# A change to a kernel

A Trainium2 kernel in raw Bass. Each change is traced through the code before it is run; then its result is given, and at the end why.

## The inputs

From the reference program:

~~~python
kernel_name = 'mk_adaln_ffn_d1_seqx_r2_033c92'
~~~

The reference program's inputs, by name, type and shape:

~~~text
x: float32 [32, 128, 2048]
condB_codebook: float32 [32]
L0_cond_weight: float32 [2048, 2048]
L0_cond_scale_log: float32 [2048, 16, 1]
L0_cond_lora_A: float32 [64, 2048]
L0_cond_lora_B: float32 [2048, 64]
L0_ffn_W_base: float32 [2048, 2048]
L0_ffn_b_base: float32 [2048]
L0_ffn_A_w: float32 [16, 2048]
L0_ffn_B_w: float32 [2048, 16]
L0_ffn_router_w: float32 [8, 2048]
L0_ffn_cores: float32 [8, 16, 16]
~~~

## The kernel

This version passes the check below. Parts that the changes do not touch are left out, as marked.

~~~python
import numpy as np
from contextlib import ExitStack
import concourse.bass as bass
import concourse.mybir as mybir
F32 = mybir.dt.float32
F32R = mybir.dt.float32r
I32 = mybir.dt.int32
U8 = mybir.dt.uint8
ALU = mybir.AluOpType
ACT = mybir.ActivationFunctionType
AXX = mybir.AxisListType.X
D = 2048
H = D // 2
NB = 16
NQ = 2 * NB
NT = 32
NE = 8
NR = 16
XW = NE + NR
DX = D + XW
NC = 32
NJ = NC - 1
NP = 7
NV = NJ - NP
SPARE_AT = (0, 3, 6, 10, 13, 16, 19)
NORM_AT, SPLIT_EVERY = 8, 6
CUT = (0, 384, 768, 1152, 1664, DX)
NCH = 5
GROW = float(2.0 ** 100)
FULL = 255.0
GROUP = (4, 4, 4, 4)
NG = len(GROUP)
FIRST = tuple(sum(GROUP[:g]) for g in range(NG + 1))
GC_BEFORE = tuple(NCH * sum(n - 1 for n in GROUP[1:max(g, 1)]) for g in range(NG))
LAST = NG - 1
N0 = GROUP[0]
NMAX = max(GROUP)
LOOK0 = 1
UNTIL_TOKENS, UNTIL_WEIGHTS = (16, 24, 32), (0, 18, 26, 32)
RAW = 2 * NMAX + 3
HIGH = 2 * NMAX
NM = 3
NS = NB * NCH
RING = 6
AHEAD = 3
ACT_CHUNKS, DVE_CHUNKS = (0, 2), (1, 3, 4)
PER_SLOT = tuple(len(range(p, NT, 3)) for p in range(3))
PER_RING = tuple(len(range(r, NS, RING)) for r in range(RING))
HOME = (2, 2, 0, 0, 1, 1)
RELEASED = (NS - 4, NS - 2, NS)
QUAD = ((1, 4), (5, 4), (9, 4), (13, 3))
NDELTA = 16 * len(QUAD)
EARLY, NDS = 8, 3
UNITS = NDELTA + 4
COMPUTE = (
    "es", "bk", "lbh", "lbl", "lah", "lal", "pd", "dl", "wg", "n", "mk", "mp", "ac", "tm", "pp", "cl", "ws", "we", "wh", "wl",
    "row", "g0", "hi", "lo", "used", "gc", "gh", "gl", "xh", "xl", "mc", "ea", "ed",
    "bw0", "bshi", "bs", "cr0", "s1", "s0", "m4", "mf", "m5", "e4", "ef", "e5",
    "mx", "nm", "ex", "sm", "rc", "pr", "z", "pz", "zt", "pm", "mh", "ml",
)
LOADS = (
    "sl", "lb0", "lb1", "cb", "id", "la", "ds0", "ds1", "ds2", "dq0", "dq1", *(f"w{r}" for r in range(RAW)), "r0", "r1", "r2",
    *(f"k{r}" for r in range(RING)), "x0", "x1", "x2", "pi0", "pi1", "pi2", "po0", "po1", "po2", "os0", "os1", "os2",
    "bw", "bb", "cr",
)
def group_of(b):
    return next(g for g in range(NG) if FIRST[g] <= b < FIRST[g + 1])
def startup():
    for q in range(2 * N0 + LOOK0):
        for j in range(NV):
            yield ("unit", q, j)
            if j == 7 and 0 < q <= 2 * N0:
                yield ("rows", q - 1)
            if j == 4 and 3 <= q <= 2 * N0 and q % 2:
                yield ("rows_out", (q - 3) // 2)
            if j == 12 and q == 2 * N0:
                yield ("x_first", 0)
        yield ("effect", q)
    yield ("rows_out", N0 - 1)
class Background:
    def __init__(self):
        self.q, self.j, self.split = 2 * N0 + LOOK0, 0, 2 * N0
    def level(self, consumed):
        yield ("unit", self.q, self.j)
        if self.j % SPLIT_EVERY == SPLIT_EVERY - 1 and (self.q, self.j) > LAST_DELTA:
            yield from self.splits(min(self.q, self.split + 1), consumed)
        self.j += 1
        if self.j == NV:
            yield ("effect", self.q)
            self.q, self.j = self.q + 1, 0
    def splits(self, until, consumed):
        while self.split < until and self.split - HIGH < consumed:
            yield ("split", self.split)
            self.split += 1
    def levels(self, until, share, consumed):
        left = NV * (until - self.q) - self.j
        for _ in range(max(0, left - int(self.total * (1 - share)))):
            yield from self.level(consumed)
    def begin(self, until):
        self.total = NV * (until - self.q) - self.j
def weights_of(g, back):
    until = UNTIL_WEIGHTS[g]
    back.begin(until)
    for s in range(NS):
        yield ("slot", g, s)
        if s % NB == NB - 1:
            yield ("chunk_out", g, s // NB)
        if s == NS - 10:
            yield ("x_first", g)
        yield from back.levels(until, min(1.0, (s + 1) / (NS - 6)), 2 * FIRST[g])
def tokens_of(g, back):
    until = UNTIL_TOKENS[g]
    back.begin(until)
    for t in range(NT):
        for c in range(NCH):
            yield ("chunk", g, t, c)
            yield from back.levels(until, min(1.0, (NCH * t + c + 1) / (NT * NCH - 10)), 2 * FIRST[g + 1])
    yield from back.splits(2 * FIRST[g + 2], 2 * FIRST[g + 1])
    yield ("close", g)
# ... lines 120 to 135 left out
def walk():
    yield from startup()
    back = Background()
    for g in range(NG):
        if g:
            yield from weights_of(g, back)
        if g < LAST:
            yield from tokens_of(g, back)
    yield from last_tokens()
class Room:
    def __init__(self, nc, ctx):
# ... lines 147 to 149 left out
        self.wr = [self.put(f"wr{r}", at, H) for r, at in enumerate(raw)]
# ... lines 151 to 153 left out
        self.lbh = self.put("lbh", at_wh, D, F32R)
        self.lb = self.put("lb", at_wh + 8192, D)
        self.lbl = self.put("lbl", at_wh + 8192, D, F32R)
        self.ds = [self.put(f"ds{k}", at_wh + 16384 + 4096 * k, H) for k in range(NDS)]
        self.la = self.put("la", at_wh + 28672, 640)
# ... lines 159 to 165 left out
        self.part = [self.put(f"part{p}", at, DX) for p, at in enumerate(at_p)]
# ... lines 167 to 172 left out
        self.dl = [self.take(f"dl{k}", H) for k in range(2)]
# ... lines 174 to 176 left out
        self.mk = [self.take(f"mk{k}", H, U8) for k in range(NM)]
        self.mp = [self.take(f"mp{k}", H, U8) for k in range(2)]
        at_las = self.top
        self.las = self.take("las", 768, F32R)
        self.sc = self.take("sc", NB * NB)
# ... lines 182 to 201 left out
        def bank(name, n=1):
            return ctx.enter_context(nc.psum_tensor(name, [128, n * 512], F32))[:]
        self.acc = bank("acc", 2)
        self.pd = bank("pd")
        self.m = [bank(f"m{c}") for c in range(NCH)]
        self.pz, self.pm, self.p5 = self.acc[:, 0:512], self.acc[:, 512:1024], self.pd
    def put(self, name, at, n, dtype=F32, rows=128):
        return self.nc.alloc_sbuf_tensor_at(name, [rows, n], dtype, offset=at)[:]
    def space(self, size):
        at = self.top
        self.top += -(-size // 32) * 32
        return at
    def take(self, name, n, dtype=F32):
        return self.put(name, self.space(n * (1 if dtype is U8 else 4)), n, dtype)
def grouped(t, a):
    return t.rearrange("p (a i) -> p a i", a=a)
def per_group(t, g0, n):
    return t[:, g0:g0 + n].unsqueeze(2).to_broadcast([128, n, 128])
def width(c):
    return CUT[c + 1] - CUT[c]
def cols(c):
    return slice(CUT[c], CUT[c + 1])
def k_landed(g, s):
    return 16 * ((g - 1) * PER_RING[s % RING] + s // RING + 1)
def slot_round(g, t):
    return 16 * (g * PER_SLOT[t % 3] + t // 3 + 1)
def wait_consumed(e, S, q):
    g = group_of(q // 2)
    if g == 0:
        e.wait_ge(S["row"], NB * (q // 2 + 1))
    else:
        e.wait_ge(S["used"], NS * g)
def wait_evacuated(e, S, g, t, c):
    if g == 0 and c in ACT_CHUNKS:
        e.wait_ge(S["ea"], len(ACT_CHUNKS) * t + ACT_CHUNKS.index(c) + 1)
    elif g == 0:
        e.wait_ge(S["ed"], len(DVE_CHUNKS) * t + DVE_CHUNKS.index(c) + 1)
    else:
        e.wait_ge(S["ed"], len(DVE_CHUNKS) * NT + NCH * NT * (g - 1) + NCH * t + c + 1)
def delta_places():
    late = [(0, j) for j in (6, 11, 16, 21)] + [(1, j) for j in range(4)]
    late += [(q, j) for q in range(2 * N0 - 2, 2 * N0 + 1) for j in range(3)][:8]
    late += [(q, j) for q in range(2 * N0 + 1, NQ) for j in range(1, NV, 3)]
    return dict(zip(late, range(EARLY, NDELTA)))
DELTA_AT = delta_places()
LAST_DELTA = max(DELTA_AT)
def unit_at(n):
    return n + (2 if n < EARLY else 4)
def narrow_at(h, r):
    return r + (EARLY + 2) * h
def raw_of(q):
    return q % RAW
def high_of(q):
    return q % HIGH
LOG2E, LN2H, LN2L = 1.4426950408889634, 0.693359375, -2.12194440054690581e-4
EXP = (1.0 / 40320, 1.0 / 5040, 1.0 / 720, 1.0 / 120, 1.0 / 24, 1.0 / 6, 0.5, 1.0, 1.0)
def scale_steps(e, R, S):
    s, kf, r, p2 = R.tmp[:, 0:256], R.tmp[:, 256:512], R.tmp[:, 512:768], R.tmp[:, 768:1024]
    k1, k2 = R.tmp[:, 1024:1280].bitcast(I32), R.tmp[:, 1280:1536].bitcast(I32)
    es = S["es"]
    e.wait_ge(S["sl"], 16)
    yield e.tensor_scalar(s, R.sc, 100.0, -110.0, ALU.min, ALU.max).then_inc(es, 1)
    e.wait_ge(es, 1)
    yield e.tensor_scalar(k2, s, LOG2E, None, ALU.mult).then_inc(es, 1)
    e.wait_ge(es, 2)
    yield e.tensor_copy(kf, k2).then_inc(es, 1)
    e.wait_ge(es, 3)
    yield e.scalar_tensor_tensor(r, kf, -LN2H, s, ALU.mult, ALU.add).then_inc(es, 1)
    e.wait_ge(es, 4)
    yield e.scalar_tensor_tensor(r, kf, -LN2L, r, ALU.mult, ALU.add).then_inc(es, 1)
    e.wait_ge(es, 5)
    yield e.tensor_scalar(p2, r, EXP[0], EXP[1], ALU.mult, ALU.add).then_inc(es, 1)
    e.wait_ge(es, 6)
    yield e.tensor_tensor(p2, p2, r, ALU.mult).then_inc(es, 1)
    for n, c in enumerate(EXP[2:-1]):
        e.wait_ge(es, 7 + n)
        yield e.scalar_tensor_tensor(p2, p2, c, r, ALU.add, ALU.mult).then_inc(es, 1)
    e.wait_ge(es, 13)
    yield e.tensor_scalar(p2, p2, EXP[-1], None, ALU.add).then_inc(es, 1)
    e.wait_ge(es, 14)
    yield e.tensor_scalar(k1, k2, 1, None, ALU.arith_shift_right).then_inc(es, 1)
    e.wait_ge(es, 15)
    yield e.tensor_tensor(k2, k2, k1, ALU.subtract).then_inc(es, 1)
    for n, k in enumerate((k1, k2)):
        e.wait_ge(es, 16 + 2 * n)
        yield e.tensor_scalar(k, k, 127.0, None, ALU.add).then_inc(es, 1)
        e.wait_ge(es, 17 + 2 * n)
        yield e.tensor_scalar(k, k, 23, None, ALU.logical_shift_left).then_inc(es, 1)
    e.wait_ge(es, 20)
    yield e.tensor_tensor(p2, p2, R.tmp[:, 1024:1280], ALU.mult).then_inc(es, 1)
    e.wait_ge(es, 21)
    yield e.tensor_tensor(R.sc, p2, R.tmp[:, 1280:1536], ALU.mult).then_inc(es, 1)
    e.wait_ge(es, 22)
    yield e.reciprocal(R.rs[:, 0:NB], R.sc[:, 0:NB]).then_inc(es, 1)
    yield e.reciprocal(R.rs[:, NB:], R.sc[:, NB:]).then_inc(es, 1)
SCALE_FIRST, SCALE_READY = 23, 24
def book_steps(e, R, S):
    cb, cn, th, dj, sm, u = R.cb, R.cn, R.th, R.dj, R.sm, R.u
    bk = S["bk"]
    e.wait_ge(S["cb"], 16)
    yield e.tensor_scalar(cn, cb, -1.0, None, ALU.mult).then_inc(bk, 1)
    e.wait_ge(bk, 1)
    yield e.tensor_tensor(cn, cn, cb, ALU.max).then_inc(bk, 1)
    e.wait_ge(bk, 2)
    yield e.tensor_reduce(sm[:, 0:1], cn, AXX, ALU.max).then_inc(bk, 1)
    e.wait_ge(bk, 3)
    yield e.tensor_scalar(sm[:, 0:1], sm[:, 0:1], 1e-8, None, ALU.max).then_inc(bk, 1)
    e.wait_ge(bk, 4)
    yield e.reciprocal(sm[:, 1:2], sm[:, 0:1]).then_inc(bk, 1)
    e.wait_ge(bk, 5)
    yield e.tensor_scalar(cn, cb, sm[:, 1:2], None, ALU.mult).then_inc(bk, 1)
    e.wait_ge(bk, 6)
    yield e.tensor_tensor(th, cn[:, 0:NJ], cn[:, 1:NC], ALU.add).then_inc(bk, 1)
    e.wait_ge(bk, 7)
    yield e.tensor_scalar(th, th, 0.5, None, ALU.mult).then_inc(bk, 1)
    yield e.tensor_tensor(dj, cn[:, 1:NC], cn[:, 0:NJ], ALU.subtract).then_inc(bk, 1)
    e.wait_ge(bk, 9)
    yield e.tensor_scalar(dj, dj, 1.0 / FULL, None, ALU.mult).then_inc(bk, 1)
    yield e.memset(u[:, 0:1], -3e38).then_inc(bk, 1)
    yield e.memset(u[:, NC:NC + 1], 3e38).then_inc(bk, 1)
    for n, g in enumerate((16, 8, 4, 2, 1)):
        m = NC // (2 * g)
        e0, e1 = g, g + 2 * g * (m - 1) + 1
        e.wait_ge(bk, 12 + 2 * n)
        yield e.tensor_tensor(u[:, e0:e1:2 * g], th[:, e0 - 1:e1 - 1:2 * g], u[:, e0 - g:e1 - g:2 * g],
                              ALU.max).then_inc(bk, 1)
        e.wait_ge(bk, 13 + 2 * n)
        yield e.tensor_tensor(u[:, e0:e1:2 * g], u[:, e0:e1:2 * g], u[:, e0 + g:e1 + g:2 * g],
                              ALU.min).then_inc(bk, 1)
    e.wait_ge(bk, 22)
    yield e.tensor_scalar(R.bj, u[:, 1:NC], -GROW, None, ALU.mult).then_inc(bk, 1)
BOOK_READY = 23
def sync_program(e, R, S, io, part, delta, out):
    def raw(q):
        b, h = q // 2, q % 2
        if q >= RAW:
            wait_consumed(e, S, q - RAW)
        e.dma_start(R.wr[raw_of(q)], io["w"][b][:, h * H:(h + 1) * H]).then_inc(S[f"w{raw_of(q)}"], 16)
    def lora(Q):
        first, n = QUAD[Q]
        e.wait_ge(S["lal"], Q)
        e.dma_start(R.la[:, 0:128 * n], io["la"][:, 128 * first:128 * (first + n)]).then_inc(S["la"], 16)
    def delta_out(n):
        ot, p = n % 16, n // 2 % NDS
        first, many = QUAD[n // 16]
        e.wait_ge(S["dl"], unit_at(n) + 1)
        e.dma_start(delta[first:first + many, :, (ot - 1) * 128:(ot + 1) * 128].rearrange("b p i -> p b i"),
                    R.ds[p][:, 0:256 * many].rearrange("p (b i) -> p b i", b=many)).then_inc(S[f"ds{p}"], 16)
    def delta_in(q):
        b, h = q // 2, q % 2
        pairs = 8 * ((b - 1) // 4) + 4 * h + 4
        for p in range(NDS):
            e.wait_ge(S[f"ds{p}"], 16 * len(range(p, pairs, NDS)))
        e.wait_ge(S["we"], q - 1)
        e.dma_start(R.dl[q % 2], delta[b, :, h * H:(h + 1) * H]).then_inc(S[f"dq{q % 2}"], 16)
    def row(r):
        if r >= 3:
            e.wait_ge(S["row"], r - 2)
        e.dma_start(R.rows[r % 3], io["wb"][r % NB]).then_inc(S[f"r{r % 3}"], 16)
    def weight(g, s):
        r, c, t = s % RING, s // NB, s % NB
        if s >= RING:
            e.wait_ge(S["used"], NS * (g - 1) + s - RING + 1)
        else:
            p = HOME[r]
            e.wait_ge(S[f"po{p}"], 16 * g * PER_SLOT[p])
        e.dma_start(R.kw[r][:, 0:width(c)], io["wb"][t][:, cols(c)]).then_inc(S[f"k{r}"], 16)
    def load_x(g, t):
        if t >= 3 and g < LAST:
            e.wait_ge(S["mc"], NCH * (NT * g + t - 2))
        elif t >= 3:
            e.wait_ge(S["mf"], 4 * (t - 2))
        elif g:
            e.wait_ge(S["mc"], NCH * NT * g)
        a, n = FIRST[g] * 128, GROUP[g] * 128
        e.dma_start(R.xw[t % 3][:, 0:n], io["x"][t][:, a:a + n]).then_inc(S[f"x{t % 3}"], 16)
    def load_part(g, t):
        if t < 3:
            e.wait_ge(S["used"], NS * (g - 1) + RELEASED[t])
        elif g < LAST:
            e.wait_ge(S[f"po{t % 3}"], slot_round(g, t - 3))
        else:
            e.wait_ge(S[f"os{t % 3}"], 16 * (t // 3))
        e.dma_start(R.part[t % 3], part[t]).then_inc(S[f"pi{t % 3}"], 16)
    def store_part(g, t):
        for c in range(NCH):
            wait_evacuated(e, S, g, t, c)
        e.dma_start(part[t], R.part[t % 3]).then_inc(S[f"po{t % 3}"], 16)
    def store_out(t):
        e.wait_ge(S["ef"], 4 * t + 4)
        e.wait_ge(S["e5"], t + 1)
        e.dma_start(out[t], R.part[t % 3][:, 0:D]).then_inc(S[f"os{t % 3}"], 16)
    e.dma_start(R.cb, io["cb"].partition_broadcast(128)).then_inc(S["cb"], 16)
    e.dma_start(R.sc, io["sl"]).then_inc(S["sl"], 16)
    e.dma_start(R.lb[:, 0:H], io["lb"][:, 0:H]).then_inc(S["lb0"], 16)
    e.dma_start(R.la, io["la"][:, 0:640]).then_inc(S["la"], 16)
    raw(0)
    e.dma_start(R.lb[:, H:D], io["lb"][:, H:D]).then_inc(S["lb1"], 16)
    raw(1)
    e.dma_start(R.idn, io["id"]).then_inc(S["id"], 16)
    for n in range(1, EARLY, 2):
        delta_out(n)
    for q in range(2, 2 * N0 + 1):
        raw(q)
    for r in range(3):
        row(r)
    lora(1)
    for ev in walk():
        what, at = ev[0], ev[1:]
        if what == "unit":
            q, j = at
            if j == 0 and 2 * N0 < q + 1 < NQ:
                raw(q + 1)
            if at in DELTA_AT:
                n = DELTA_AT[at]
                if n % 2:
                    delta_out(n)
                if n % 16 == 3 and n // 16 + 1 < len(QUAD):
                    lora(n // 16 + 1)
            if j == 5 and 1 <= q < NQ - 1:
                delta_in(q + 1)
            if at == (1, 12):
                e.wait_ge(S["es"], SCALE_READY)
                load_x(0, 0)
                load_x(0, 1)
        elif what == "rows":
            for r in range(8 * at[0] + 3, min(8 * at[0] + 11, NB * N0)):
                row(r)
        elif what == "slot":
# ... lines 431 to 458 left out
        elif what == "split" and at[0] == NQ - 1:
            e.wait_ge(S["bw0"], 1)
            for k in (0, 32, 64):
                e.dma_start(R.bw[k:k + NR, :], io["bw"]).then_inc(S["bw"], 16)
            for k in (0, 64):
                e.dma_start(R.bw[k + NR:k + NR + 1, :], io["b"]).then_inc(S["bb"], 16)
            e.wait_ge(S["cr0"], 1)
            for k in (0, 32, 64):
                e.dma_start(R.cr[:, k:k + NR], io["cores"]).then_inc(S["cr"], 16)
        elif what == "step":
            t = at[0]
            if 0 <= t < NT - 2:
                load_x(LAST, t + 2)
            if t >= 1:
                store_out(t - 1)
        elif what == "last" and at[1] == 2 and 1 <= at[0] < NT - 2:
            load_part(LAST, at[0] + 2)
    store_out(NT - 1)
    for p in range(3):
        e.wait_ge(S[f"os{p}"], 16 * PER_SLOT[p])
def tensor_program(e, R, S):
    def narrow(h, r):
        at = narrow_at(h, r)
        bank = (R.pd, R.m[NCH - 1])[at % 2]
        if at >= 2:
            e.wait_ge(S["dl"], at - 1)
        e.wait_ge(S["lal"], 1)
        e.wait_ge(S["lbl"], h + 1)
        for k in range(4):
            ot = slice(h * H + (4 * r + k) * 128, h * H + (4 * r + k + 1) * 128)
            e.matmul(bank[:, k * 128:(k + 1) * 128], R.lbh[:, ot], R.las[:, 0:128], start=True, stop=False)
            done = e.matmul(bank[:, k * 128:(k + 1) * 128], R.lbl[:, ot], R.las[:, 0:128], start=False, stop=True)
        done.then_inc(S["pd"], 1)
    def wide(n):
        at, ot = unit_at(n), slice(n % 16 * 128, (n % 16 + 1) * 128)
        first, w = 128 * (n < 16), 128 * QUAD[n // 16][1]
        if n < EARLY:
            bank = (R.pd, R.m[NCH - 1])[at % 2]
            e.wait_ge(S["dl"], at - 1)
        else:
            bank = R.pd
            e.wait_ge(S["dl"], at)
        if n % 16 == 0:
            e.wait_ge(S["lal"], n // 16 + 1)
        e.matmul(bank[:, 0:w], R.lbh[:, ot], R.las[:, first:first + w], start=True, stop=False)
        e.matmul(bank[:, 0:w], R.lbl[:, ot], R.las[:, first:first + w], start=False, stop=True).then_inc(S["pd"], 1)
    def own(b, c):
        return CUT[c] <= b * 128 < CUT[c + 1]
    def one(bank, b, c):
        o = b * 128 - CUT[c]
        return e.matmul(bank[:, o:o + 128], R.idn, R.idn, start=False, stop=True)
    def rows(q):
        b, h = q // 2, q % 2
        e.wait_ge(S["we"], q + 1)
        if q == 0:
            e.wait_ge(S["dl"], EARLY + 4)
        for t in range(8 * h, 8 * h + 8):
            r = NB * b + t
            e.wait_ge(S[f"r{r % 3}"], 16 * (r // 3 + 1))
            for c in range(NCH):
                if t == 0 and b:
                    e.wait_ge(S["lo"], NCH * (b - 1) + c + 1)
                done = e.matmul(R.m[c][:, 0:width(c)], R.wr[raw_of(q)][:, (t % 8) * 128:(t % 8 + 1) * 128],
                                R.rows[r % 3][:, cols(c)], start=t == 0, stop=t == NB - 1 and not own(b, c))
            done.then_inc(S["row"], 1)
        if h:
            if b == 0:
                e.wait_ge(S["id"], 16)
            one(R.m[next(c for c in range(NCH) if own(b, c))], b,
                next(c for c in range(NCH) if own(b, c))).then_inc(S["g0"], 1)
    def slot(g, s):
        c, t, n = s // NB, s % NB, GROUP[g]
        if s == 0:
            e.wait_ge(S["wl"], 2 * FIRST[g + 1] - 2 * N0)
        e.wait_ge(S["gl"], NS * (g - 1) + s + 1)
        h, w = t // 8, width(c)
        for i in range(n):
            b, v = FIRST[g] + i, c * n + i
            q = 2 * b + h
            bank = R.m[v % NCH]
            if t == 0:
                if v < NCH:
                    wait_evacuated(e, S, g - 1, NT - 1, v)
                else:
                    e.wait_ge(S["lo"], NCH * FIRST[g] + v - NCH + 1)
            at = slice((t % 8) * 128, (t % 8 + 1) * 128)
# ... lines 545 to 551 left out
            if i == n - 1:
                done.then_inc(S["used"], 1)
            elif t == NB - 1:
                done.then_inc(S["gc"], 1)
    def product(g, t, c, stop):
        n, w = GROUP[g], width(c)
        for k in range(n):
            at = slice(k * 128, (k + 1) * 128)
            xh, xl = R.xh[t % 3][:, at], R.xl[t % 3][:, at]
            gh, gl = R.gh[k][:, cols(c)], R.gl[k][:, cols(c)]
            e.matmul(R.m[c][:, 0:w], xh, gh, start=k == 0, stop=False)
            e.matmul(R.m[c][:, 0:w], xh, gl, start=False, stop=False)
            done = e.matmul(R.m[c][:, 0:w], xl, gh, start=False, stop=stop and k == n - 1)
        return done
    def ready(g, t, c):
        if t == 0:
            n = GROUP[g]
            if g == 0:
                e.wait_ge(S["lo"], NCH * (n - 1) + c + 1)
            else:
                e.wait_ge(S["lo"], NCH * FIRST[g] + max(NCH * (n - 1) + c, c * n + n - 1) + 1)
    def chunk(g, t, c):
        if c == 0:
            e.wait_ge(S["xl"], NT * g + t + 1)
        ready(g, t, c)
        if t:
            wait_evacuated(e, S, g, t - 1, c)
        product(g, t, c, True).then_inc(S["mc"], 1)
    def route(t):
        e.wait_ge(S["xl"], NT * LAST + t + 1)
        ready(LAST, t, NCH - 1)
        if t:
            e.wait_ge(S["e4"], t)
        product(LAST, t, NCH - 1, True).then_inc(S["m4"], 1)
    def low(bank, t, c, start):
        c0, c1 = CUT[c], min(CUT[c + 1], D)
        return e.matmul(bank[:, 0:c1 - c0], R.sa[t % 3], R.bs[:, c0:c1], start=start, stop=True)
    def last(t, c):
        ready(LAST, t, c)
        if t:
            e.wait_ge(S["ef"], 4 * (t - 1) + c + 1)
        product(LAST, t, c, False)
        if c == 0:
            e.wait_ge(S["ml"], t + 1)
            if t == 0:
                e.wait_ge(S["bs"], 1)
        low(R.m[c], t, c, False).then_inc(S["mf"], 1)
    def rest(t):
        if t:
            e.wait_ge(S["e5"], t)
        else:
            e.wait_ge(S["dl"], UNITS)
        low(R.p5, t, NCH - 1, True).then_inc(S["m5"], 1)
    def turn(t):
        e.wait_ge(S["z"], t + 1)
        if t:
            e.wait_ge(S["zt"], t)
        else:
            e.wait_ge(S["cl"], NQ)
        e.transpose(R.pz[:, 0:128], R.z, R.idn).then_inc(S["pz"], 1)
    def mix(t):
        e.wait_ge(S["zt"], t + 1)
        if t:
            e.wait_ge(S["ml"], t)
        else:
            e.wait_ge(S["cr"], 48)
        e.matmul(R.pm[0:96, 0:128], R.cr, R.zt, start=True, stop=True).then_inc(S["pm"], 1)
    narrow(0, 0)
    narrow(0, 1)
    for n in range(EARLY):
        wide(n)
    narrow(1, 0)
    narrow(1, 1)
    for ev in walk():
        what, at = ev[0], ev[1:]
        if what == "unit":
            if at in DELTA_AT:
                wide(DELTA_AT[at])
        elif what == "rows":
            rows(*at)
        elif what == "slot":
            slot(*at)
        elif what == "chunk":
            chunk(*at)
        elif what == "route":
# ... lines 637 to 643 left out
        elif what == "rest":
            rest(*at)
def scalar_program(e, R, S):
    def lora_b(h):
        e.wait_ge(S[f"lb{h}"], 16)
        e.activation(R.lbh[:, h * H:(h + 1) * H], R.lb[:, h * H:(h + 1) * H], ACT.Copy).then_inc(S["lbh"], 1)
    def lora_a(Q):
        w = 128 * QUAD[Q][1] + 128 * (Q == 0)
        e.wait_ge(S["la"], 16 * (Q + 1))
        if Q:
            e.wait_ge(S["pd"], unit_at(16 * Q - 1) + 1)
        e.activation(R.las[:, 0:w], R.la[:, 0:w], ACT.Copy).then_inc(S["lah"], 1)
    def narrow(h, r):
        at = narrow_at(h, r)
        e.wait_ge(S["pd"], at + 1)
        e.activation(R.dl[h][:, r * 512:(r + 1) * 512], (R.pd, R.m[NCH - 1])[at % 2], ACT.Copy,
                     scale=0.5).then_inc(S["dl"], 1)
    def wide(n):
        at, p, ot, many = unit_at(n), n // 2 % NDS, n % 2 * 128, QUAD[n // 16][1]
        bank = (R.pd, R.m[NCH - 1])[at % 2] if n < EARLY else R.pd
        e.wait_ge(S["pd"], at + 1)
        if n >= 2 * NDS and n % 2 == 0:
            e.wait_ge(S[f"ds{p}"], 16 * (n // (2 * NDS)))
        e.activation(R.ds[p][:, 0:256 * many].rearrange("p (b i) -> p b i", b=many)[:, :, ot:ot + 128],
                     bank[:, 0:128 * many].rearrange("p (b i) -> p b i", b=many), ACT.Copy,
                     scale=0.5).then_inc(S["dl"], 1)
    def unit(q, j):
        k, w = NV * q + j, R.wr[raw_of(q)]
        if j == 0:
            e.wait_ge(S["n"], q + 1)
            if q == 0:
                e.wait_ge(S["bk"], BOOK_READY)
        if k >= NM:
            e.wait_ge(S["ac"], k - NM + 1)
        e.activation(R.mk[k % NM], w, ACT.Identity, bias=R.bj[:, j:j + 1], scale=GROW).then_inc(S["mk"], 1)
        if j in SPARE_AT:
            i = SPARE_AT.index(j)
            k = NP * q + i
            if k >= 2:
                e.wait_ge(S["tm"], k - 1)
            e.activation(R.mp[k % 2], w, ACT.Identity, bias=R.bj[:, NV + i:NV + i + 1], scale=GROW).then_inc(S["mp"], 1)
    def split(q):
        e.wait_ge(S["we"], q + 1)
        if q == 2 * N0:
            e.wait_ge(S["pd"], UNITS)
            e.wait_ge(S["lal"], len(QUAD))
            for p in range(NDS):
                e.wait_ge(S[f"ds{p}"], 16 * len(range(p, NDELTA // 2, NDS)))
        if q - HIGH >= 2 * N0:
            wait_consumed(e, S, q - HIGH)
        e.activation(R.wh[high_of(q)], R.wr[raw_of(q)], ACT.Copy).then_inc(S["wh"], 1)
    def weight(g, s):
        r, w = s % RING, width(s // NB)
        e.wait_ge(S[f"k{r}"], k_landed(g, s))
        e.activation(R.kh[r][:, 0:w], R.kw[r][:, 0:w], ACT.Copy).then_inc(S["gh"], 1)
    def rows_out(b):
        e.wait_ge(S["g0"], b + 1)
        for c in range(NCH):
            e.activation(R.gh[b][:, cols(c)], R.m[c][:, 0:width(c)], ACT.Copy).then_inc(S["hi"], 1)
    def chunk_out(g, c):
        n = GROUP[g]
        for i in range(n):
            v = c * n + i
            if i < n - 1:
                e.wait_ge(S["gc"], GC_BEFORE[g] + c * (n - 1) + i + 1)
            else:
                e.wait_ge(S["used"], NS * (g - 1) + NB * (c + 1))
            e.activation(R.gh[i][:, cols(c)], R.m[v % NCH][:, 0:width(c)], ACT.Copy).then_inc(S["hi"], 1)
    def split_x(g, t):
        n = GROUP[g] * 128
        e.wait_ge(S[f"x{t % 3}"], slot_round(g, t))
        e.activation(R.xh[t % 3][:, 0:n], R.xw[t % 3][:, 0:n], ACT.Copy).then_inc(S["xh"], 1)
    def evacuate(t, c):
        if t >= 3 and c == ACT_CHUNKS[0]:
            e.wait_ge(S[f"po{t % 3}"], slot_round(0, t - 3))
        e.wait_ge(S["mc"], NCH * t + c + 1)
        e.activation(R.part[t % 3][:, cols(c)], R.m[c][:, 0:width(c)], ACT.Copy).then_inc(S["ea"], 1)
    def low_weights():
        e.wait_ge(S["bw"], 48)
        e.wait_ge(S["bb"], 32)
        e.wait_ge(S["cl"], NQ)
        e.wait_ge(S["pp"], NP * NQ)
        e.activation(R.bs, R.bw[0:96, :], ACT.Copy).then_inc(S["bshi"], 1)
    def exps(t):
        e.wait_ge(S["nm"], t + 1)
        e.activation(R.ex, R.part[t % 3][:, D + NR:DX], ACT.Exp, bias=R.st[:, 1:2], scale=1.0).then_inc(S["ex"], 1)
    def turn(t):
        e.wait_ge(S["pz"], t + 1)
        if t:
            e.wait_ge(S["pm"], t)
        e.activation(R.zt, R.pz[:, 0:128], ACT.Copy).then_inc(S["zt"], 1)
    def mix(t):
        e.wait_ge(S["pm"], t + 1)
        if t == 0:
            e.wait_ge(S["s0"], 3)
        if t >= 3:
            e.wait_ge(S["m5"], t - 2)
        for k in (0, 32, 64):
            e.activation(R.sa[t % 3][k:k + NR, :], R.pm[k:k + NR, 0:128], ACT.Copy).then_inc(S["mh"], 1)
    lora_b(0)
    lora_a(0)
    lora_b(1)
    narrow(0, 0)
    narrow(0, 1)
    for n in range(EARLY):
        wide(n)
    narrow(1, 0)
    narrow(1, 1)
    for ev in walk():
        what, at = ev[0], ev[1:]
        if what == "unit":
            q, j = at
            unit(q, j)
            if at in DELTA_AT:
                n = DELTA_AT[at]
                wide(n)
                if n % 16 == 15 and n // 16 + 1 < len(QUAD):
                    lora_a(n // 16 + 1)
        elif what == "rows_out":
            rows_out(*at)
# ... lines 764 to 791 left out
            turn(*at)
        elif what == "mix":
            mix(*at)
        elif what == "last":
            t, c = at
            if c == 2 and t + 2 < NT:
                split_x(LAST, t + 2)
def vector_program(e, R, S):
    def lora_a(Q):
        w, lo = 128 * QUAD[Q][1] + 128 * (Q == 0), slice(64, 128)
        e.wait_ge(S["lah"], Q + 1)
        e.tensor_tensor(R.las[lo, 0:w], R.la[lo, 0:w], R.las[lo, 0:w].bitcast(F32), ALU.subtract).then_inc(S["lal"], 1)
    scales, book = scale_steps(e, R, S), book_steps(e, R, S)
    for step in range(max(SCALE_READY, BOOK_READY)):
        next(scales, None)
        next(book, None)
        if step == 8:
            lora_a(0)
    def unit(q, j):
        k = NV * q + j
        e.wait_ge(S["mk"], k + 1)
        if j == 0:
            if q:
                e.wait_ge(S["cl"], q)
            e.scalar_tensor_tensor(R.acc, R.mk[k % NM], R.dj[:, j:j + 1], R.wr[raw_of(q)], ALU.mult,
                                   ALU.subtract).then_inc(S["ac"], 1)
        else:
            e.wait_ge(S["ac"], k)
            e.scalar_tensor_tensor(R.acc, R.mk[k % NM], R.dj[:, j:j + 1], R.acc, ALU.mult,
                                   ALU.add).then_inc(S["ac"], 1)
        if j == NV - 1:
            e.wait_ge(S["ac"], k + 1)
            e.wait_ge(S["pp"], NP * (q + 1))
            e.scalar_tensor_tensor(R.wr[raw_of(q)], R.acc, R.cn[:, 0:1], R.pp, ALU.add, ALU.add).then_inc(S["cl"], 1)
    def low_part(k, c, bank, count):
        e.wait_ge(S["hi"], count)
        e.tensor_tensor(R.gl[k][:, cols(c)], bank[:, 0:width(c)], R.gh[k][:, cols(c)].bitcast(F32),
                        ALU.subtract).then_inc(S["lo"], 1)
    def evacuate(g, t, c):
        p = R.part[t % 3][:, cols(c)]
        if g == 0 and c in DVE_CHUNKS:
            if t >= 3 and c == DVE_CHUNKS[0]:
                e.wait_ge(S[f"po{t % 3}"], slot_round(0, t - 3))
            e.wait_ge(S["mc"], NCH * t + c + 1)
            e.tensor_copy(p, R.m[c][:, 0:width(c)]).then_inc(S["ed"], 1)
        elif g:
            if c == 0:
                e.wait_ge(S[f"pi{t % 3}"], slot_round(g - 1, t))
            e.wait_ge(S["mc"], NCH * (NT * g + t) + c + 1)
            e.tensor_tensor(p, R.m[c][:, 0:width(c)], p, ALU.add).then_inc(S["ed"], 1)
    def weight(g, s):
        r, w = s % RING, width(s // NB)
        e.wait_ge(S["gh"], NS * (g - 1) + s + 1)
        e.tensor_tensor(R.kl[r][:, 0:w], R.kw[r][:, 0:w], R.kh[r][:, 0:w].bitcast(F32),
                        ALU.subtract).then_inc(S["gl"], 1)
    def route(t):
        p, st = R.part[t % 3], R.st
        e.wait_ge(S[f"pi{t % 3}"], slot_round(LAST - 1, t))
        e.wait_ge(S["m4"], t + 1)
        e.tensor_tensor(p[:, cols(NCH - 1)], R.m[NCH - 1][:, 0:width(NCH - 1)], p[:, cols(NCH - 1)],
                        ALU.add).then_inc(S["e4"], 1)
        e.wait_ge(S["e4"], t + 1)
        e.tensor_reduce(st[:, 0:1], p[:, D + NR:DX], AXX, ALU.max).then_inc(S["mx"], 1)
        e.wait_ge(S["mx"], t + 1)
        e.tensor_scalar(st[:, 1:2], st[:, 0:1], -1.0, None, ALU.mult).then_inc(S["nm"], 1)
        e.wait_ge(S["ex"], t + 1)
        e.tensor_reduce(st[:, 2:3], R.ex, AXX, ALU.add).then_inc(S["sm"], 1)
        e.wait_ge(S["sm"], t + 1)
        e.reciprocal(st[:, 3:4], st[:, 2:3]).then_inc(S["rc"], 1)
# ... lines 861 to 867 left out
    def mix(t):
        sa = R.sa[t % 3][32:32 + NR, :]
        e.wait_ge(S["mh"], 3 * t + 3)
        e.tensor_tensor(sa, R.pm[32:32 + NR, 0:128], sa.bitcast(F32), ALU.subtract).then_inc(S["ml"], 1)
    def finish(t, c):
        p = R.part[t % 3][:, cols(c)]
        e.wait_ge(S["mf"], 4 * t + c + 1)
        e.tensor_tensor(p, R.m[c][:, 0:width(c)], p, ALU.add).then_inc(S["ef"], 1)
    def rest(t):
        p = R.part[t % 3][:, CUT[NCH - 1]:D]
        e.wait_ge(S["m5"], t + 1)
        e.tensor_tensor(p, R.p5[:, 0:D - CUT[NCH - 1]], p, ALU.add).then_inc(S["e5"], 1)
    for ev in walk():
        what, at = ev[0], ev[1:]
# ... lines 882 to 906 left out
        elif what == "split" and at[0] == NQ - 1:
            e.wait_ge(S["we"], NQ)
            e.memset(R.bw, 0.0).then_inc(S["bw0"], 1)
            e.wait_ge(S["pd"], UNITS)
            e.memset(R.cr, 0.0).then_inc(S["cr0"], 1)
        elif what == "slot":
# ... lines 913 to 922 left out
            mix(*at)
        elif what == "last":
            t, c = at
            if c:
                finish(t, c - 1)
        elif what == "rest":
            finish(at[0], NCH - 2)
            rest(*at)
def gpsimd_program(e, R, S):
    def normalise(q):
        w, d = R.wr[raw_of(q)], R.dl[q % 2]
        e.wait_ge(S[f"w{raw_of(q)}"], 16 * (q // RAW + 1))
        for r in range(2):
            part = slice(512 * r, 512 * r + 512)
            if q < 2:
                e.wait_ge(S["dl"], narrow_at(q, r) + 1)
            elif r == 0:
                e.wait_ge(S[f"dq{q % 2}"], 16 * (q // 2))
            e.tensor_tensor(w[:, part], w[:, part], d[:, part], ALU.add).then_inc(S["wg"], 1)
        e.wait_ge(S["wg"], 2 * q + 2)
        e.wait_ge(S["es"], SCALE_FIRST if q < 2 else SCALE_READY)
        e.tensor_tensor(grouped(w, 8), grouped(w, 8), per_group(R.rs, 8 * q, 8), ALU.mult).then_inc(S["n"], 1)
    def spare(q, i):
        k = NP * q + i
        w = R.wr[raw_of(q)]
        e.wait_ge(S["mp"], k + 1)
        if k == 0:
            e.wait_ge(S["bk"], BOOK_READY)
            e.wait_ge(S["n"], 1)
        else:
            e.wait_ge(S["pp"], k)
        e.tensor_scalar(R.tm, R.mp[k % 2], R.dj[:, NV + i:NV + i + 1], 0.0, ALU.mult, ALU.add).then_inc(S["tm"], 1)
        if i == 0 and q:
            e.wait_ge(S["cl"], q)
        e.wait_ge(S["tm"], k + 1)
        e.tensor_tensor(R.pp, R.pp if i else w, R.tm, ALU.add).then_inc(S["pp"], 1)
    def effective(q):
        w = R.wr[raw_of(q)]
        e.wait_ge(S["cl"], q + 1)
        e.tensor_tensor(grouped(w, 8), grouped(w, 8), per_group(R.sc, 8 * q, 8), ALU.mult).then_inc(S["ws"], 1)
        e.wait_ge(S["ws"], q + 1)
        e.tensor_tensor(w, w, R.dl[q % 2], ALU.add).then_inc(S["we"], 1)
    def split(q):
        e.wait_ge(S["wh"], q - 2 * N0 + 1)
        e.tensor_tensor(R.wl[raw_of(q)], R.wr[raw_of(q)], R.wh[high_of(q)].bitcast(F32),
                        ALU.subtract).then_inc(S["wl"], 1)
    def split_x(g, t):
        n = GROUP[g] * 128
        e.wait_ge(S["xh"], NT * g + t + 1)
        e.tensor_tensor(R.xl[t % 3][:, 0:n], R.xw[t % 3][:, 0:n], R.xh[t % 3][:, 0:n].bitcast(F32),
                        ALU.subtract).then_inc(S["xl"], 1)
    def clear():
        e.wait_ge(S["pd"], UNITS)
        for k in range(3):
            e.memset(R.sa[k].bitcast(F32), 1.0).then_inc(S["s1"], 1)
        e.wait_ge(S["s1"], 3)
        for k in range(3):
            e.memset(R.sa[k][32:64, :].bitcast(F32), 0.0).then_inc(S["s0"], 1)
            e.wait_ge(S["s0"], k + 1)
    def lora_b(h):
        at = slice(h * H, (h + 1) * H)
        e.wait_ge(S["lbh"], h + 1)
        e.tensor_tensor(R.lbl[:, at], R.lb[:, at], R.lbh[:, at].bitcast(F32), ALU.subtract).then_inc(S["lbl"], 1)
    lora_b(0)
    lora_b(1)
    normalise(0)
    for ev in walk():
        what, at = ev[0], ev[1:]
        if what == "unit":
            q, j = at
            if j in SPARE_AT:
                spare(q, SPARE_AT.index(j))
            if j == NORM_AT and q + 1 < NQ:
                normalise(q + 1)
        elif what == "effect":
            effective(*at)
        elif what == "split":
            split(*at)
# ... lines 1001 to 1015 left out
def build(nc, io, out):
    part = nc.dram_tensor("part", [NT, 128, DX], F32, kind="Internal").ap()
    delta = nc.dram_tensor("delta", [NB, 128, D], F32, kind="Internal").ap()
    with ExitStack() as ctx:
        R = Room(nc, ctx)
        S = {name: ctx.enter_context(nc.semaphore(f"s_{name}")) for name in COMPUTE}
        S.update({name: ctx.enter_context(nc.semaphore(f"d_{name}")) for name in LOADS})
        with nc.Block() as block:
            @block.sync
            def _(e):
                sync_program(e, R, S, io, part, delta, out)
            @block.scalar
            def _(e):
                scalar_program(e, R, S)
            @block.vector
            def _(e):
                vector_program(e, R, S)
            @block.gpsimd
            def _(e):
                gpsimd_program(e, R, S)
            @block.tensor
            def _(e):
                tensor_program(e, R, S)
def kernel(x, condB_codebook, L0_cond_weight, L0_cond_scale_log, L0_cond_lora_A, L0_cond_lora_B, L0_ffn_W_base,
# ... lines 1040 to 1042 left out
    def lay(a):
        return np.ascontiguousarray(a)
    x = np.asarray(x)
    wide = np.concatenate([np.asarray(L0_ffn_W_base), np.asarray(L0_ffn_A_w), np.asarray(L0_ffn_router_w)], axis=0)
    la, lb = np.asarray(L0_cond_lora_A), np.asarray(L0_cond_lora_B)
# ... lines 1048 to 1061 left out
    io = {k: nc.dram_tensor(f"in_{k}", a.shape, F32, kind="ExternalInput").ap() for k, a in arrays.items()}
    out = nc.dram_tensor("out", [NT, 128, D], F32, kind="ExternalOutput").ap()
# ... lines 1064 to 1067 left out
~~~

## The check

Each version is built for the chip and then run in the instruction-level simulator with its race detector on. The run must end, and the outputs must be finite and agree with the reference within bounds. A version can fail by a data race, a semaphore race, a deadlock, NaN or inf, wrong values, a read of memory that it has not written, or a refusal by the build. The simulator fills memory that was never written with NaN and refuses most reads of bytes that still belong to an earlier tile.

## Change 1, to the kernel above

~~~diff
--- before.py
+++ after.py
@@ -50,8 +50,9 @@
 RELEASED = (NS - 4, NS - 2, NS)
 QUAD = ((1, 4), (5, 4), (9, 4), (13, 3))
 NDELTA = 16 * len(QUAD)
-EARLY, NDS = 8, 3
-UNITS = NDELTA + 4
+NARROW, NDS = 4, 3
+UNITS = NDELTA + NARROW
+BOOK_LAG = 4
 COMPUTE = (
     "es", "bk", "lbh", "lbl", "lah", "lal", "pd", "dl", "wg", "n", "mk", "mp", "ac", "tm", "pp", "cl", "ws", "we", "wh", "wl",
     "row", "g0", "hi", "lo", "used", "gc", "gh", "gl", "xh", "xl", "mc", "ea", "ed",
@@ -239,16 +240,14 @@
     else:
         e.wait_ge(S["ed"], len(DVE_CHUNKS) * NT + NCH * NT * (g - 1) + NCH * t + c + 1)
 def delta_places():
-    late = [(0, j) for j in (6, 11, 16, 21)] + [(1, j) for j in range(4)]
+    late = [(0, j) for j in range(6, NV, 2)] + [(1, j) for j in range(7)]
     late += [(q, j) for q in range(2 * N0 - 2, 2 * N0 + 1) for j in range(3)][:8]
     late += [(q, j) for q in range(2 * N0 + 1, NQ) for j in range(1, NV, 3)]
-    return dict(zip(late, range(EARLY, NDELTA)))
+    return dict(zip(late, range(NDELTA)))
 DELTA_AT = delta_places()
 LAST_DELTA = max(DELTA_AT)
 def unit_at(n):
-    return n + (2 if n < EARLY else 4)
-def narrow_at(h, r):
-    return r + (EARLY + 2) * h
+    return n + NARROW
 def raw_of(q):
     return q % RAW
 def high_of(q):
@@ -391,16 +390,14 @@
         e.wait_ge(S["ef"], 4 * t + 4)
         e.wait_ge(S["e5"], t + 1)
         e.dma_start(out[t], R.part[t % 3][:, 0:D]).then_inc(S[f"os{t % 3}"], 16)
+    e.dma_start(R.sc, io["sl"]).then_inc(S["sl"], 16)
     e.dma_start(R.cb, io["cb"].partition_broadcast(128)).then_inc(S["cb"], 16)
-    e.dma_start(R.sc, io["sl"]).then_inc(S["sl"], 16)
     e.dma_start(R.lb[:, 0:H], io["lb"][:, 0:H]).then_inc(S["lb0"], 16)
     e.dma_start(R.la, io["la"][:, 0:640]).then_inc(S["la"], 16)
     raw(0)
     e.dma_start(R.lb[:, H:D], io["lb"][:, H:D]).then_inc(S["lb1"], 16)
     raw(1)
     e.dma_start(R.idn, io["id"]).then_inc(S["id"], 16)
-    for n in range(1, EARLY, 2):
-        delta_out(n)
     for q in range(2, 2 * N0 + 1):
         raw(q)
     for r in range(3):
@@ -477,31 +474,28 @@
     for p in range(3):
         e.wait_ge(S[f"os{p}"], 16 * PER_SLOT[p])
 def tensor_program(e, R, S):
-    def narrow(h, r):
-        at = narrow_at(h, r)
-        bank = (R.pd, R.m[NCH - 1])[at % 2]
-        if at >= 2:
-            e.wait_ge(S["dl"], at - 1)
-        e.wait_ge(S["lal"], 1)
-        e.wait_ge(S["lbl"], h + 1)
+    def narrow(n):
+        h, r = n // 2, n % 2
+        if n == 0:
+            e.wait_ge(S["la"], 16)
+        e.wait_ge(S[f"lb{h}"], 16)
+        if n >= 2:
+            e.wait_ge(S["dl"], n - 1)
         for k in range(4):
             ot = slice(h * H + (4 * r + k) * 128, h * H + (4 * r + k + 1) * 128)
-            e.matmul(bank[:, k * 128:(k + 1) * 128], R.lbh[:, ot], R.las[:, 0:128], start=True, stop=False)
-            done = e.matmul(bank[:, k * 128:(k + 1) * 128], R.lbl[:, ot], R.las[:, 0:128], start=False, stop=True)
+            done = e.matmul((R.pd, R.m[NCH - 1])[n % 2][:, k * 128:(k + 1) * 128], R.lb[0:64, ot], R.la[0:64, 0:128],
+                            start=True, stop=True)
         done.then_inc(S["pd"], 1)
     def wide(n):
         at, ot = unit_at(n), slice(n % 16 * 128, (n % 16 + 1) * 128)
         first, w = 128 * (n < 16), 128 * QUAD[n // 16][1]
-        if n < EARLY:
-            bank = (R.pd, R.m[NCH - 1])[at % 2]
-            e.wait_ge(S["dl"], at - 1)
-        else:
-            bank = R.pd
-            e.wait_ge(S["dl"], at)
+        if n in (0, 8):
+            e.wait_ge(S["lbl"], n // 8 + 1)
         if n % 16 == 0:
             e.wait_ge(S["lal"], n // 16 + 1)
-        e.matmul(bank[:, 0:w], R.lbh[:, ot], R.las[:, first:first + w], start=True, stop=False)
-        e.matmul(bank[:, 0:w], R.lbl[:, ot], R.las[:, first:first + w], start=False, stop=True).then_inc(S["pd"], 1)
+        e.wait_ge(S["dl"], at)
+        e.matmul(R.pd[:, 0:w], R.lbh[:, ot], R.las[:, first:first + w], start=True, stop=False)
+        e.matmul(R.pd[:, 0:w], R.lbl[:, ot], R.las[:, first:first + w], start=False, stop=True).then_inc(S["pd"], 1)
     def own(b, c):
         return CUT[c] <= b * 128 < CUT[c + 1]
     def one(bank, b, c):
@@ -511,7 +505,7 @@
         b, h = q // 2, q % 2
         e.wait_ge(S["we"], q + 1)
         if q == 0:
-            e.wait_ge(S["dl"], EARLY + 4)
+            e.wait_ge(S["dl"], NARROW)
         for t in range(8 * h, 8 * h + 8):
             r = NB * b + t
             e.wait_ge(S[f"r{r % 3}"], 16 * (r // 3 + 1))
@@ -616,12 +610,8 @@
         else:
             e.wait_ge(S["cr"], 48)
         e.matmul(R.pm[0:96, 0:128], R.cr, R.zt, start=True, stop=True).then_inc(S["pm"], 1)
-    narrow(0, 0)
-    narrow(0, 1)
-    for n in range(EARLY):
-        wide(n)
-    narrow(1, 0)
-    narrow(1, 1)
+    for n in range(NARROW):
+        narrow(n)
     for ev in walk():
         what, at = ev[0], ev[1:]
         if what == "unit":
@@ -653,19 +643,17 @@
         if Q:
             e.wait_ge(S["pd"], unit_at(16 * Q - 1) + 1)
         e.activation(R.las[:, 0:w], R.la[:, 0:w], ACT.Copy).then_inc(S["lah"], 1)
-    def narrow(h, r):
-        at = narrow_at(h, r)
-        e.wait_ge(S["pd"], at + 1)
-        e.activation(R.dl[h][:, r * 512:(r + 1) * 512], (R.pd, R.m[NCH - 1])[at % 2], ACT.Copy,
-                     scale=0.5).then_inc(S["dl"], 1)
+    def narrow(n):
+        h, r = n // 2, n % 2
+        e.wait_ge(S["pd"], n + 1)
+        e.activation(R.dl[h][:, r * 512:(r + 1) * 512], (R.pd, R.m[NCH - 1])[r], ACT.Copy, scale=0.5).then_inc(S["dl"], 1)
     def wide(n):
         at, p, ot, many = unit_at(n), n // 2 % NDS, n % 2 * 128, QUAD[n // 16][1]
-        bank = (R.pd, R.m[NCH - 1])[at % 2] if n < EARLY else R.pd
         e.wait_ge(S["pd"], at + 1)
         if n >= 2 * NDS and n % 2 == 0:
             e.wait_ge(S[f"ds{p}"], 16 * (n // (2 * NDS)))
         e.activation(R.ds[p][:, 0:256 * many].rearrange("p (b i) -> p b i", b=many)[:, :, ot:ot + 128],
-                     bank[:, 0:128 * many].rearrange("p (b i) -> p b i", b=many), ACT.Copy,
+                     R.pd[:, 0:128 * many].rearrange("p (b i) -> p b i", b=many), ACT.Copy,
                      scale=0.5).then_inc(S["dl"], 1)
     def unit(q, j):
         k, w = NV * q + j, R.wr[raw_of(q)]
@@ -743,12 +731,8 @@
     lora_b(0)
     lora_a(0)
     lora_b(1)
-    narrow(0, 0)
-    narrow(0, 1)
-    for n in range(EARLY):
-        wide(n)
-    narrow(1, 0)
-    narrow(1, 1)
+    for n in range(NARROW):
+        narrow(n)
     for ev in walk():
         what, at = ev[0], ev[1:]
         if what == "unit":
@@ -801,15 +785,22 @@
         w, lo = 128 * QUAD[Q][1] + 128 * (Q == 0), slice(64, 128)
         e.wait_ge(S["lah"], Q + 1)
         e.tensor_tensor(R.las[lo, 0:w], R.la[lo, 0:w], R.las[lo, 0:w].bitcast(F32), ALU.subtract).then_inc(S["lal"], 1)
+    def first_sum():
+        e.wait_ge(S["w0"], 16)
+        e.wait_ge(S["dl"], 2)
+        e.tensor_tensor(R.wr[0], R.wr[0], R.dl[0], ALU.add).then_inc(S["wg"], 1)
     scales, book = scale_steps(e, R, S), book_steps(e, R, S)
-    for step in range(max(SCALE_READY, BOOK_READY)):
+    for step in range(BOOK_READY + BOOK_LAG):
         next(scales, None)
-        next(book, None)
-        if step == 8:
-            lora_a(0)
+        if step >= BOOK_LAG:
+            next(book, None)
+        if step == 16:
+            first_sum()
+    lora_a(0)
     def unit(q, j):
         k = NV * q + j
-        e.wait_ge(S["mk"], k + 1)
+        if j % 2 == 0:
+            e.wait_ge(S["mk"], k + 2)
         if j == 0:
             if q:
                 e.wait_ge(S["cl"], q)
@@ -932,14 +923,13 @@
     def normalise(q):
         w, d = R.wr[raw_of(q)], R.dl[q % 2]
         e.wait_ge(S[f"w{raw_of(q)}"], 16 * (q // RAW + 1))
-        for r in range(2):
-            part = slice(512 * r, 512 * r + 512)
-            if q < 2:
-                e.wait_ge(S["dl"], narrow_at(q, r) + 1)
-            elif r == 0:
-                e.wait_ge(S[f"dq{q % 2}"], 16 * (q // 2))
-            e.tensor_tensor(w[:, part], w[:, part], d[:, part], ALU.add).then_inc(S["wg"], 1)
-        e.wait_ge(S["wg"], 2 * q + 2)
+        if q == 1:
+            e.wait_ge(S["dl"], NARROW)
+        elif q:
+            e.wait_ge(S[f"dq{q % 2}"], 16 * (q // 2))
+        if q:
+            e.tensor_tensor(w, w, d, ALU.add).then_inc(S["wg"], 1)
+        e.wait_ge(S["wg"], q + 1)
         e.wait_ge(S["es"], SCALE_FIRST if q < 2 else SCALE_READY)
         e.tensor_tensor(grouped(w, 8), grouped(w, 8), per_group(R.rs, 8 * q, 8), ALU.mult).then_inc(S["n"], 1)
     def spare(q, i):
@@ -958,7 +948,10 @@
         e.tensor_tensor(R.pp, R.pp if i else w, R.tm, ALU.add).then_inc(S["pp"], 1)
     def effective(q):
         w = R.wr[raw_of(q)]
-        e.wait_ge(S["cl"], q + 1)
+        if q < 2 * N0:
+            e.wait_ge(S["ac"], NV * (q + 1) + 1)
+        else:
+            e.wait_ge(S["cl"], q + 1)
         e.tensor_tensor(grouped(w, 8), grouped(w, 8), per_group(R.sc, 8 * q, 8), ALU.mult).then_inc(S["ws"], 1)
         e.wait_ge(S["ws"], q + 1)
         e.tensor_tensor(w, w, R.dl[q % 2], ALU.add).then_inc(S["we"], 1)
@@ -982,10 +975,11 @@
     def lora_b(h):
         at = slice(h * H, (h + 1) * H)
         e.wait_ge(S["lbh"], h + 1)
+        e.wait_ge(S["pd"], 2 * h + 2)
         e.tensor_tensor(R.lbl[:, at], R.lb[:, at], R.lbh[:, at].bitcast(F32), ALU.subtract).then_inc(S["lbl"], 1)
+    normalise(0)
     lora_b(0)
     lora_b(1)
-    normalise(0)
     for ev in walk():
         what, at = ev[0], ev[1:]
         if what == "unit":
~~~

### Trace

1. Hunks in order.
   - Constants: `EARLY` goes; `NARROW = 4`, `BOOK_LAG = 4`, `UNITS = 68` (unchanged value).
   - `delta_places`: units 0 to 15 are all placed in the walk; `unit_at(n) = n + 4`.
   - Sync: `sl` is loaded before `cb`; the early `delta_out` loop is removed.
   - Tensor: `narrow(n)` reads `R.lb[0:64]` and `R.la[0:64, 0:128]` in F32; `wide` uses only `R.pd`; `rows(0)` waits `dl >= 4`.
   - Scalar: the matching `narrow` and `wide`.
   - Vector: `first_sum` adds `dl[0]` into `wr[0]`; `lora_a(0)` moves behind the scale and book steps; `mk` is waited for in pairs.
   - Gpsimd: `normalise` does one whole add; `effective` waits `ac`; `lora_b` also waits `pd` and follows `normalise(0)`.

2. `delta_places` by hand. `range(6, 24, 2)` gives 9 places (0,6) to (0,22), for n = 0..8. `(1, 0..6)` gives n = 9..15. The next 8 are (6,0) to (8,1), n = 16..23. The last 40 take five q's at 8 each, q = 9..13. The map has 64 entries and the last is (13,22). Thus n = 3 sits at (0,12).

3. PSUM banks of the narrow and wide units. `narrow(2)` waits `dl >= 1`, so `pd` is evacuated; `narrow(3)` waits `dl >= 2`, so `m[4]` is. `wide(0)` waits `dl >= 4` and `wide(15)` waits `dl >= 19`, so every earlier evacuation is done. `rows(0)` overwrites `m[4]` after `dl >= 4`, which covers `narrow(3)`. Each matmul of `narrow` is its own group over its own 128 columns, and the Trainium skill says a starting matmul clears bits and not data. This closes.

4. `lb` and `lbl` share an address. Can gpsimd overwrite `lb` while the PE reads it? `e.wait_ge(S["pd"], 2 * h + 2)` asks 2 for h = 0 and 4 for h = 1, and the PE's last readers of those halves are narrow 1 and narrow 3. The scalar read is covered by `lbh`. Closed.

5. Masks. Vector at even j waits `mk >= k + 2`; mask k+1 needs `ac >= k - 1`, and `ac` is k by then. j = 22 covers 23, as NV is even. No cycle. The mask buffers are still released by `ac`.

6. `effective(q)` for q < 8 waits `ac >= 24(q+1)+1`, which is unit (q+1, 0). Vector issues that one after `wait_ge(S["cl"], q + 1)`, so `cl` is implied. Can it hang? Unit (q+1, 0) needs masks of q+1, hence `n >= q + 2`, and `normalise(q + 1)` is at j = 8 of q, ahead of `effective(q)`. The spare mask of (q+1, 0) needs `tm >= 7q + 6`, also earlier on gpsimd. q = 7 uses unit (8,0), which is in `startup()`. No hang.

7. `first_sum`: it waits `w0` and `dl >= 2`, so both operands are in place. `normalise(0)` waits `wg >= 1`, and gpsimd adds to `wg` only afterwards, so the counter has ordered owners. `normalise(1)` waits `dl >= 4` and `wg >= 2`. `dl[0]` is refilled only after `we >= 1`. Closed.

8. Who overwrites `R.la` now that the PE reads it directly? Sync's `lora(1)` after the three `row` loads waits only `lal >= 1` and writes `R.la[:, 0:512]`. `lal` comes from vector's `lora_a(0)`, which follows `first_sum` (`dl >= 2`) and waits `lah >= 1`. `dl >= 2` proves narrow 0 and 1 done. `narrow(2)` and `narrow(3)` read `R.la[0:64, 0:128]` and signal `pd` 3 and 4; `dl` 3 and 4 follow. Does any other wait before `lora(1)` see them? `raw(2..8)` has q < 11 and no wait; `row(0..2)` has none; the `delta_out` waits on `dl` were removed. The printed scale and book steps wait only `sl`, `cb`, `es` and `bk`. So the DMA write and the PE reads of narrow 2 and 3 are not ordered. In time the reads probably come first, but no semaphore says so.

9. Next, the walk on sync: `if n % 16 == 3 and n // 16 + 1 < len(QUAD): lora(n // 16 + 1)`. Formerly n = 3 was an early unit and never in `DELTA_AT`. Now, at (0,12), n = 3 gives `lora(1)`. The standalone `lora(1)` before the walk is outside the diff's removed lines, so it remains. `lora(1)` is issued twice.

10. Effects. Both DMAs write the same `R.la[:, 0:512]`. The second waits `lal >= 1` and, through `delta_out(3)`, `dl >= 8`; nothing waits `la >= 32` before it. The Trainium skill (DMA page) states that two DMAs through one engine or queue are not ordered, only the completion semaphore orders them. So two writes of the same bytes are unordered.

11. The count of `la` is also off: initial 16, then 32, then 48 after the duplicate. Scalar's `lora_a(1)` waits 32 at n = 15, which the first `lora(1)` already supplies. `lora_a(2)` waits 48, which the duplicate already supplies without `lora(2)` (issued at n = 19); `lora_a(3)` waits 64, supplied by `lora(2)` instead of `lora(3)`.

12. Would it be wrong values? The duplicate carries the same data, and n = 19 to 31 leaves much time before `lora_a(2)`, so values would probably hold. The fault is in ordering.

13. `delta_out` and `delta_in`. `delta_in(2)` needs 4 pairs, n = 7 at (0,20), ahead of (1,5). `delta_in(3)` needs 8, n = 15 at (1,6), ahead of (2,5). The `ds` ring: even n = 6 waits the store of pair 0, issued at (0,8). Closed.

14. Weighing. The left-out parts of `sync_program` come after the first `lora(1)` and handle other walk events; neither `lora(1)` depends on them. Two unordered sets of accesses to `R.la` are certain on the printed code: PE reads against the first reload, then reload against reload. Both come before the scalar wait on `la >= 32`. The forecast is a data race on `R.la`.

Verdict before the run: it fails with a data race (chance of passing: 4 in 100).

### Result

The version failed with a data race.

~~~text
RaceCondition: Single-core race (core 0)
WRITE(la_85) without proper synchronization with prior op READ(la_85) which is PE instruction #16, but this WRITE is only synchronized with PE instructions through #8. The current op is SDMA packets on HWDGE queue of SP (qSPDynamicHW) engines 0,1,2,3,4,5,6,7,8,9,10,11,12,13,14,15 (#18 on engine 0).
Prior Instruction I-12202 :  PE Matmult out=[dt.float32@m4_set+384:[[512, 128], [1, 128]]] in=[dt.float32@la_85_set:[[640, 64], [1, 128]], dt.float32@lb_80_set+1920:[[2048, 64], [1, 128]]] start_tensor_calc=True stop_tensor_calc=True tile_size=(64, 128) tile_position=(0, 0)  update:S[s_pd]++1
Current Instruction I-181 :  SP DMACopy wait:S[s_lal]>=1 out=[dt.float32@la_85_set:[[640, 128], [1, 512]]] in=[dt.float32@in_la_set+640:[[2048, 128], [1, 512]]] queue=qSPDynamicHW mode=Copy oob_is_err=True cce_op=AluOpType.bypass single_packet=False ant_dge_precooked=True  update:S[d_la]+=16
~~~

## Trying a fix

Step 8 found this fault. I-181 is the standalone `lora(1)`, waiting only `s_lal>=1`; PE #16 is the last matmul of narrow 3, reading `la_85`, while only PE #8, the end of narrow 1, is covered. The walk already issues `lora(1)` at n = 3.

~~~diff
--- before.py
+++ after.py
@@ -403,5 +403,4 @@
     for r in range(3):
         row(r)
-    lora(1)
     for ev in walk():
         what, at = ev[0], ev[1:]
~~~

The remaining `lora(1)` follows `delta_out(3)`, whose `dl >= 8` covers narrow 2 and 3, and its `lal >= 1` covers both other readers of `R.la`. The loads then bring `la` to 16, 32, 48 and 64, as scalar's waits ask. Scalar needs 32 only at (1,6), after sync's (0,12), so no new cycle appears. The risk left is a second fault in the reordered startup, for instance an alias in the left-out layout of `Room`. Chance of passing: 85 in 100.

The patched version passed the check.

The run confirms that dropping the standalone call removes the race, and no second fault showed in the simulator; the patched version was not run on a chip. This is a cure: the one `lora(1)` left follows `delta_out(3)`, so the order is enforced. It gives up issuing that reload before the walk. Cover of the narrow reads now rests on the call's place behind `delta_out(3)`, since `lora` itself waits only `lal`.

## Why change 1 failed

Before the change PE read only `R.las`. The readers of `R.la` were scalar and vector, and `lal` covered both.

The deciding rule, from the Trainium skill's architecture page, is that engines meet only through semaphores and unsynchronised access is a real hazard. The chip therefore lacks the order too.

The trace in hindsight. The forecast was right, and by the right cause. Step 8 decided it: each narrow unit is four matmuls, so the narrow 0 and 1 that it found covered end at the message's PE #8, and the uncovered narrow 2 and 3 end at PE #16. Steps 9 to 11 found a second fault, the reload issued twice, with `la` one reload ahead. The failing run does not show it, since it stopped at the first pair, and no run tested it alone. The patched version lacks it, because the standalone call is gone. Step 5's "No cycle" tested only `ac`; the passing run shows that the patched version does not hang there. Step 14's remark that the left-out sync lines come later holds for the first pair.

To carry over. When an engine starts reading a staging buffer directly instead of its rounded copy, check that the wait guarding the buffer's reload covers that engine's last read. When a unit moves from a prologue into a walk, check which index conditions in the walk it now triggers.
